# A change to a kernel

A Trainium2 kernel in Tile for eight cores. Each change is traced through the code before it is run; then its result is given, and at the end why.

## The inputs

From the reference program:

~~~python
kernel_name = 'mk_adaln_d1_jaxref_r2_9c056e'
~~~

The reference program's inputs, by name, type and shape, before any split over the cores:

~~~text
L0_attn_x: bfloat16 [8, 1024, 512]
L0_attn_wq: bfloat16 [4, 512, 128]
L0_attn_wk: bfloat16 [4, 512, 128]
L0_attn_wv: bfloat16 [4, 512, 128]
L0_attn_wo: bfloat16 [512, 512]
L0_ffn_W1: bfloat16 [512, 2048]
L0_ffn_b1: bfloat16 [2048]
L0_ffn_W2: bfloat16 [2048, 512]
L0_ffn_b2: bfloat16 [512]
L0_c: bfloat16 [8, 512]
L0_wmod: bfloat16 [512, 3072]
~~~

## The kernel

This version passes the check below.

~~~python
import numpy as np
import ml_dtypes
from concourse import bass, mybir
from concourse.libnrt import (
    PhysicalAddress,
    get_dma_mask_from_physical,
    logical_to_physical_core_id,
)
AF = mybir.ActivationFunctionType
ALU = mybir.AluOpType
AX = mybir.AxisListType
BF = mybir.dt.bfloat16
F32 = mybir.dt.float32
I32 = mybir.dt.int32
P = 128
T, D, NH, DH, INTER = 1024, 512, 4, 128, 2048
RC_LO, RC_HI = 1e-25, 1e20
NT = T // P
ALL = ("core_a", "core_b", "hbm")
POOL = mybir.EngineType.Pool
PE = mybir.EngineType.PE
ACT = mybir.EngineType.Activation
DVE = mybir.EngineType.DVE
SP = mybir.EngineType.SP
def input_shard_spec():
    return {"L0_attn_x": (ALL, None, None), "L0_c": (ALL, None)}
def _rope_tables():
    half = 32
    dims = np.arange(half, dtype=np.float32)
    freqs = np.power(np.float32(10000.0), -dims / np.float32(half)).astype(np.float32)
    rad = np.arange(T, dtype=np.float32)[None, :] * freqs[:, None]
    tab = np.stack([np.cos(rad), np.sin(rad)], axis=1)
    tab = np.tile(tab, (4, 1, 1))
    return np.ascontiguousarray(tab.astype(ml_dtypes.bfloat16))
def kernel(tc, ins, outs):
    nc = tc.nc
    x_in, c_in = ins["L0_attn_x"], ins["L0_c"]
    out = outs[0]
    tab_dram = nc.inline_tensor(_rope_tables(), name="rope_tab")
    per = tc.sbuf_pool(name="per", bufs=1)
    psum = tc.psum_pool(name="psum", bufs=1)
    with per as per, psum as psum:
        def pt(shape, dt, tag, bufs, name=None):
            return psum.tile(shape, dt, tag=tag, bufs=bufs, name=name or tag)
        def mm_tile():
            return pt([P, 512], F32, "mm", 3)
        x_sb = per.tile([P, NT, D], BF, name="x_sb")
        wo_sb = per.tile([P, NH, D], BF, name="wo_sb")
        w1_sb = per.tile([P, 4, INTER], BF, name="w1_sb")
        w2_sb = per.tile([P, 16, D], BF, name="w2_sb")
        b1_raw = per.tile([P, 16], BF, name="b1_raw")
        b1_sb = per.tile([P, 16], F32, name="b1_sb")
        b2_sb = per.tile([P, D], BF, name="b2_sb")
        ident = per.tile([P, P], BF, name="ident")
        ones = per.tile([P, P], BF, name="ones")
        modc = per.tile([P, 24], F32, name="modc")
        gaB = per.tile([P, D], BF, name="gaB")
        gbB = per.tile([P, D], BF, name="gbB")
        b2g = per.tile([P, D], F32, name="b2g")
        x1 = per.tile([P, NT, D], F32, name="x1")
        oT = per.tile([P, NH, T], BF, name="oT")
        out_sb = per.tile([P, NT, D], BF, name="out_sb")
        early = tc.sbuf_pool(name="early", bufs=1)
        with early as early:
            w_raw = early.tile([P, 2, NH, 4, DH], BF, tag="PT", bufs=2, name="w_raw")
            wk_raw, wq_raw = w_raw[:, 0], w_raw[:, 1]
            wv_raw = early.tile([P, NH, 4, DH], BF, name="wv_raw")
            wmod = [per.tile([P, 4, D], BF, tag="hT", bufs=2, name="wmod0"), early.tile([P, 4, D], BF, tag="PT", bufs=2, name="wmod1")]
            c_sb = early.tile([P, 4], BF, name="c_sb")
            tab = early.tile([P, 2, T], BF, name="tab")
            xv = x_in[0].rearrange("(t p) d -> p t d", p=P)
            wmv = ins["L0_wmod"].rearrange("(p k) n -> p k n", k=4)
            def load_w(raw, nm, eng):
                eng.dma_start(out=raw, in_=ins[nm].rearrange("h (p k) e -> p h k e", k=4))
            nc.sync.dma_start(out=x_sb[:, 0:1, :], in_=xv[:, 0:1, :])
            nc.sync.dma_start(out=c_sb[:], in_=c_in[0].rearrange("(p k) -> p k", k=4))
            nc.sync.dma_start(out=x_sb[:, 1:2, :], in_=xv[:, 1:2, :])
            nc.sync.dma_start(out=x_sb[:, 2:4, :], in_=xv[:, 2:4, :])
            nc.sync.dma_start(out=wmod[0][:], in_=wmv[:, :, 0:D])
            nc.sync.dma_start(out=wmod[1][:], in_=wmv[:, :, D : 2 * D])
            load_w(wv_raw[:], "L0_attn_wv", nc.sync)
            load_w(wk_raw, "L0_attn_wk", nc.sync)
            nc.sync.dma_start(out=tab[:, :, 0:512], in_=tab_dram[:, :, 0:512])
            nc.sync.dma_start(out=x_sb[:, 4:8, :], in_=xv[:, 4:8, :])
            load_w(wq_raw, "L0_attn_wq", nc.sync)
            nc.sync.dma_start(out=tab[:, :, 512:1024], in_=tab_dram[:, :, 512:1024])
            wmod2 = per.tile([P, 4, 4 * D], BF, tag="hT", bufs=2, name="wmod2")
            nc.sync.dma_start(out=wmod2[:], in_=wmv[:, :, 2 * D : 6 * D])
            nc.sync.dma_start(out=wo_sb[:], in_=ins["L0_attn_wo"].rearrange("(h p) n -> p h n", p=P))
            nc.sync.dma_start(out=b1_raw[:], in_=ins["L0_ffn_b1"].rearrange("(p m) -> p m", m=16))
            nc.sync.dma_start(out=b2_sb[:], in_=ins["L0_ffn_b2"][:].unsqueeze(0).broadcast_to([P, D]))
            nc.sync.dma_start(out=w1_sb[:], in_=ins["L0_ffn_W1"].rearrange("(k p) n -> p k n", p=P))
            nc.sync.dma_start(out=w2_sb[:], in_=ins["L0_ffn_W2"].rearrange("(p m) n -> p m n", m=16))
            nc.gpsimd.memset(ones[:], 1.0)
            nc.gpsimd.affine_select(
                out=ident[:], in_=ones[:], pattern=[[1, P]], compare_op=ALU.is_equal,
                fill=0.0, base=0, channel_multiplier=-1,
            )
            warm = per.tile([P, 512], BF, name="warm")
            nc.gpsimd.memset(warm[:], 1.0)
            eps = early.tile([P, 1], F32, name="eps")
            nc.vector.memset(eps[:], 1e-5)
            junk = early.tile([P, 2], F32, name="junk")
            def warm_up(n):
                mp = mm_tile()
                for _ in range(n):
                    nc.tensor.matmul(mp[:], lhsT=warm[:, 0:P], rhs=warm[:], start=True, stop=True)
            sc = early.tile([P, 4], F32, name="sc")
            sc2 = early.tile([P, 4, 2], BF, name="sc2")
            def silu_c():
                nc.gpsimd.tensor_scalar(out=sc[:], in0=sc[:], scalar1=1.0, scalar2=None, op0=ALU.add)
                nc.vector.reciprocal(out=sc[:], in_=sc[:])
                nc.gpsimd.tensor_tensor(out=sc[:], in0=c_sb[:], in1=sc[:], op=ALU.mult)
                nc.gpsimd.tensor_copy(out=sc2[:, :, 0], in_=sc[:])
                nc.gpsimd.tensor_tensor(out=sc2[:, :, 1], in0=sc[:], in1=sc2[:, :, 0], op=ALU.subtract)
            def mod_cols(mp, src, col0, strided, b0, nblk):
                for b in range(b0, b0 + nblk):
                    for k in range(4):
                        if strided:
                            lhsT = src[:, k, b % 4 : b % 4 + 4 * (P - 1) + 1 : 4]
                        else:
                            lhsT = src[:, k, col0 + b * P : col0 + (b + 1) * P]
                        nc.tensor.matmul(
                            mp[:, 2 * b : 2 * b + 2], lhsT=lhsT, rhs=sc2[:, k, :],
                            start=k == 0, stop=k == 3,
                        )
            def mod_reduce(mp, dst0, nblk):
                nc.vector.tensor_reduce(
                    out=modc[:, dst0 : dst0 + nblk],
                    in_=mp[:, 0 : 2 * nblk].rearrange("p (b two) -> p b two", two=2),
                    axis=AX.X, op=ALU.add,
                )
            def newton(var, v, y, a):
                nc.vector.tensor_scalar(out=v, in0=var, scalar1=1e-5, scalar2=None, op0=ALU.add)
                nc.vector.tensor_scalar(
                    out=y.bitcast(I32), in0=v.bitcast(I32), scalar1=1, scalar2=None, op0=ALU.logical_shift_right)
                nc.vector.tensor_scalar(
                    out=y.bitcast(I32), in0=y.bitcast(I32), scalar1=-1.0, scalar2=float(0x5F3759DF),
                    op0=ALU.mult, op1=ALU.add,
                )
                for _ in range(2):
                    nc.vector.tensor_tensor(out=a, in0=y, in1=y, op=ALU.mult)
                    nc.vector.tensor_tensor(out=a, in0=a, in1=v, op=ALU.mult)
                    nc.vector.tensor_scalar(out=a, in0=a, scalar1=-0.5, scalar2=1.5, op0=ALU.mult, op1=ALU.add)
                    nc.vector.tensor_tensor(out=y, in0=y, in1=a, op=ALU.mult)
            def ln_stats(pool, src_fn, n, tag):
                mv = pool.tile([P, n, 2], F32, tag=tag + "mv", bufs=2, name=tag + "mv")
                for i in range(n):
                    st = pool.tile([P, 6], F32, tag=tag + "st", bufs=4, name=tag + "st")
                    nc.vector.bn_stats(out=st[:], in_=src_fn(i))
                    nc.vector.bn_aggr(out=mv[:, i, :], in_=st[:])
                v = pool.tile([P, n], F32, tag=tag + "v", bufs=2, name=tag + "v")
                y = pool.tile([P, n], F32, tag=tag + "y", bufs=2, name=tag + "y")
                a = pool.tile([P, n], F32, tag=tag + "a", bufs=2, name=tag + "a")
                newton(mv[:, :, 1], v[:], y[:], a[:])
                return mv, y
            def ln_apply(dst, src, mv, y, i):
                nc.vector.tensor_scalar(
                    out=dst, in0=src, scalar1=mv[:, i, 0:1], scalar2=y[:, i : i + 1],
                    op0=ALU.subtract, op1=ALU.mult,
                )
            xnT = per.tile([P, 4, T], BF, tag="xh", bufs=1, name="xnT")
            QT = early.tile([P, NH, T], BF, name="QT")
            KT = early.tile([P, NH, T], BF, name="KT")
            V = early.tile([P, NT, NH, DH + 2], BF, name="V")
            nc.gpsimd.memset(V[:, :, :, DH : DH + 1], 1.0)
            xns1 = {}
            mv1 = early.tile([P, NT, 2], F32, name="mv1")
            sd1 = early.tile([P, NT], F32, name="sd1")
            rs1 = early.tile([P, NT], F32, name="rs1")
            nb1 = early.tile([P, NT], F32, name="nb1")
            for g in range(2):
                xns1[g] = [per.tile([P, D], BF, tag="xn2", bufs=4, name="xn") for _ in range(4)]
            st1 = {}
            def ln1_bn(t):
                st1[t] = early.tile([P, 6], F32, tag="l1st", bufs=4, name="l1st")
                nc.vector.bn_stats(out=st1[t][:], in_=x_sb[:, t, :])
            def ln1_ag(t):
                nc.vector.bn_aggr(out=mv1[:, t, :], in_=st1[t][:])
            def ln1_sd(t0, t1):
                nc.scalar.activation(sd1[:, t0:t1], mv1[:, t0:t1, 1], AF.Sqrt, bias=eps[:, 0:1])
            def ln1_rs(t0, t1):
                nc.vector.reciprocal(out=rs1[:, t0:t1], in_=sd1[:, t0:t1])
            def ln1_apply(t, by_act):
                dst = xns1[t // 4][t % 4][:]
                if by_act:
                    nc.scalar.activation(
                        dst, x_sb[:, t, :], AF.Identity, bias=nb1[:, t : t + 1], scale=rs1[:, t : t + 1])
                else:
                    nc.vector.tensor_scalar(
                        out=dst, in0=x_sb[:, t, :], scalar1=mv1[:, t, 0:1], scalar2=rs1[:, t : t + 1],
                        op0=ALU.subtract, op1=ALU.mult,
                    )
            def ln1_tps():
                return [pt([P, 2, 512], BF, "tr", 1), pt([P, 2, 512], BF, "s", 2)]
            def ln1_transpose(g, tps, order=(0, 1, 2, 3)):
                for i in order:
                    for k in range(4):
                        nc.tensor.transpose(
                            tps[k // 2][:, k % 2, i * P : (i + 1) * P], xns1[g][i][:, k : k + 4 * (P - 1) + 1 : 4],
                            ident[:],
                        )
            def ln1_evac(g, tps, parts=1):
                w = 512 // parts
                for part in range(parts):
                    for kk in range(2):
                        for k2 in range(2):
                            k = kk * 2 + k2
                            c0 = part * w
                            dst = xnT[:, k, g * 512 + c0 : g * 512 + c0 + w]
                            src = tps[kk][:, k2, c0 : c0 + w]
                            if kk == 0:
                                nc.vector.tensor_scalar(
                                    out=dst, in0=src, scalar1=modc[:, 4 + k : 5 + k], scalar2=modc[:, k : k + 1],
                                    op0=ALU.mult, op1=ALU.add,
                                )
                            else:
                                nc.scalar.activation(
                                    dst, src, AF.Identity, bias=modc[:, k : k + 1], scale=modc[:, 4 + k : 5 + k])
            wk_s = early.tile([P, 4, 4, P], BF, name="wk_s")
            wq_s = early.tile([P, 4, 4, P], BF, name="wq_s")
            def reorder(dst, raw, eng):
                for s in range(2):
                    eng.tensor_copy(
                        out=dst[:, :, s, :].rearrange("p k (h e) -> p k h e", h=NH),
                        in_=raw[:, :, :, s * 32 : s * 32 + 32].rearrange("p h k e -> p k h e"),
                    )
                for s in range(2):
                    eng.tensor_copy(
                        out=dst[:, :, 2 + s, :].rearrange("p k (h e) -> p k h e", h=2),
                        in_=raw[:, 2 * s : 2 * s + 2, :, 64:128].rearrange("p h k e -> p k h e"),
                    )
            def rope(dst, eo, g):
                gs = slice(g * 512, (g + 1) * 512)
                e, o = eo
                cs, sn = tab[:, 0, gs], tab[:, 1, gs]
                pr = [early.tile([P, 512], BF, tag="pr%d" % j, bufs=2, name="pr") for j in range(4)]
                nc.vector.tensor_tensor(out=pr[0][:], in0=e[:], in1=cs, op=ALU.mult)
                nc.vector.tensor_tensor(out=pr[1][:], in0=o[:], in1=sn, op=ALU.mult)
                nc.gpsimd.tensor_tensor(out=pr[2][:], in0=e[:], in1=sn, op=ALU.mult)
                nc.gpsimd.tensor_tensor(out=pr[3][:], in0=o[:], in1=cs, op=ALU.mult)
                for r, (a, b, op) in enumerate(((0, 1, ALU.subtract), (2, 3, ALU.add))):
                    for h in range(NH):
                        hs = slice(32 * h, 32 * h + 32)
                        nc.vector.tensor_tensor(
                            out=dst[32 * r : 32 * r + 32, h, gs], in0=pr[a][hs, :], in1=pr[b][hs, :], op=op)
            def qk_units(dst, w, g):
                gs = slice(g * 512, (g + 1) * 512)
                eo = []
                for s in range(4):
                    mp = mm_tile()
                    for k in range(4):
                        nc.tensor.matmul(mp[:], lhsT=w[:, k, s, :], rhs=xnT[:, k, gs], start=k == 0, stop=k == 3)
                    if s < 2:
                        t = early.tile([P, 512], BF, tag="eo%d" % s, bufs=2, name="eo")
                        nc.scalar.copy(t[:], mp[:])
                        eo.append(t)
                    else:
                        for h2 in range(2):
                            nc.scalar.copy(dst[64:128, 2 * (s - 2) + h2, gs], mp[64 * h2 : 64 * h2 + 64, :])
                    yield
                    if s == 1:
                        rope(dst, eo, g)
            def v_units(g):
                for t in range(4 * g, 4 * g + 4):
                    mp = mm_tile()
                    for k in range(4):
                        nc.tensor.matmul(
                            mp[:].rearrange("p (h e) -> p h e", h=NH), lhsT=xnT[:, k, t * P : (t + 1) * P],
                            rhs=wv_raw[:, :, k, :], start=k == 0, stop=k == 3,
                        )
                    nc.scalar.copy(V[:, t, :, 0:DH], mp[:].rearrange("p (h e) -> p h e", h=NH))
                    yield
            o_tiles = {}
            PTs = {}
            rcs = early.tile([P, 2 * NT * NH // 2], F32, name="rcs")
            okt = early.tile([P, NT * NH], F32, name="okt")
            okm = early.tile([P, 1], F32, name="okm")
            okb = early.tile([P, 1], BF, name="okb")
            flag = early.tile([1, 1], I32, name="flag")
            def safe_flag():
                nc.vector.tensor_scalar(out=okt[:], in0=rcs[:], scalar1=RC_LO, scalar2=None, op0=ALU.is_ge)
                nc.vector.scalar_tensor_tensor(
                    out=okt[:], in0=rcs[:], scalar=RC_HI, in1=okt[:], op0=ALU.is_le, op1=ALU.mult)
                nc.vector.tensor_reduce(out=okm[:], in_=okt[:], axis=AX.X, op=ALU.min)
                nc.vector.tensor_copy(out=okb[:], in_=okm[:])
                op = pt([P, 2, DH + 2], F32, "o", 2)
                nc.tensor.matmul(op[0:1, 0, 0:1], lhsT=okb[:], rhs=ones[:, 0:1], start=True, stop=True)
                nc.vector.tensor_scalar(
                    out=flag[:], in0=op[0:1, 0, 0:1], scalar1=P - 0.5, scalar2=None, op0=ALU.is_lt)
            def attn_true_max(g):
                for h in range(NH):
                    for ii in range(4):
                        t = 4 * g + ii
                        n = (t + 1) * P
                        sb = early.tile([P, T], F32, tag="PT", bufs=2, name="sb")
                        pb = early.tile([P, 2, T], BF, tag="PT", bufs=2, name="pb")
                        for c0 in range(0, n, 512):
                            w = min(512, n - c0)
                            mp = mm_tile()
                            nc.tensor.matmul(
                                mp[:, 0:w], lhsT=QT[:, h, t * P : n], rhs=KT[:, h, c0 : c0 + w], start=True, stop=True)
                            nc.scalar.copy(sb[:, c0 : c0 + w], mp[:, 0:w])
                        nc.gpsimd.affine_select(
                            out=sb[:, t * P : n], in_=sb[:, t * P : n], pattern=[[-1, P]],
                            compare_op=ALU.is_ge, fill=-1e30 * DH, base=0, channel_multiplier=1,
                        )
                        mx = early.tile([P, 1], F32, tag="mx", bufs=2, name="mx")
                        nc.vector.reduce_max(out=mx[:], in_=sb[:, 0:n], axis=AX.X)
                        nc.vector.tensor_scalar(out=mx[:], in0=mx[:], scalar1=-1.0 / DH, scalar2=None, op0=ALU.mult)
                        nc.scalar.activation(pb[:, 0, 0:n], sb[:, 0:n], AF.Exp, scale=1.0 / DH, bias=mx[:, 0:1])
                        tp = pt([P, NT, P], BF, "tr", 1)
                        for j in range(t + 1):
                            nc.tensor.transpose(tp[:, j, :], pb[:, 0, j * P : (j + 1) * P], ident[:])
                        nc.vector.tensor_copy(
                            out=pb[:, 1, 0:n], in_=tp[:, 0 : t + 1, :].rearrange("p j q -> p (j q)"))
                        op = pt([P, 2, DH + 2], F32, "o", 2)
                        for j in range(t + 1):
                            nc.tensor.matmul(
                                op[:, 0, 0 : DH + 1], lhsT=pb[:, 1, j * P : (j + 1) * P], rhs=V[:, j, h, 0 : DH + 1],
                                start=j == 0, stop=j == t,
                            )
                        rc = early.tile([P, 1], F32, tag="rc", bufs=2, name="rc")
                        nc.vector.reciprocal(out=rc[:], in_=op[:, 0, DH : DH + 1])
                        nc.vector.tensor_scalar(
                            out=o_tiles[g][:, ii, h * DH : (h + 1) * DH], in0=op[:, 0, 0:DH], scalar1=rc[:, 0:1],
                            scalar2=None, op0=ALU.mult,
                        )
            def attn_s(g, h, after=None):
                PT = early.tile([P, NT, 512], BF, tag="PT", bufs=2, name="PT")
                PTs[g, h] = PT
                for j in range(4 * g + 4):
                    i0 = max(j * P, g * 512)
                    lo = i0 - g * 512
                    sp = pt([P, 512], F32, "s", 2)
                    nc.tensor.matmul(
                        sp[:, lo:512], lhsT=KT[:, h, j * P : (j + 1) * P], rhs=QT[:, h, i0 : (g + 1) * 512],
                        start=True, stop=True,
                    )
                    nc.scalar.activation(PT[:, j, lo:512], sp[:, lo:512], AF.Exp, scale=1.0 / DH)
                    if j >= 4 * g:
                        nc.gpsimd.affine_select(
                            out=PT[:, j, lo : lo + P], in_=PT[:, j, lo : lo + P], pattern=[[1, P]],
                            compare_op=ALU.is_ge, fill=0.0, base=0, channel_multiplier=-1,
                        )
                    if after is not None and j == 4 * g + 3:
                        after(h)
                    yield
            def attn_pv(g, h):
                PT = PTs[g, h]
                for ip in range(2):
                    op = pt([P, 2, DH + 2], F32, "o", 2)
                    for i2 in range(2):
                        ii = ip * 2 + i2
                        n = 4 * g + ii + 1
                        for j in range(n):
                            nc.tensor.matmul(
                                op[:, i2, 0 : DH + 1], lhsT=PT[:, j, ii * P : (ii + 1) * P], rhs=V[:, j, h, 0 : DH + 1],
                                start=j == 0, stop=j == n - 1,
                            )
                            if g == 1 and j == 3:
                                yield
                        if i2 == 0:
                            yield
                    c = 4 * (2 * g + ip) + h
                    rc = rcs[:, 2 * c : 2 * c + 2].unsqueeze(2)
                    nc.vector.reciprocal(out=rc, in_=op[:, :, DH : DH + 1])
                    nc.vector.tensor_tensor(
                        out=o_tiles[g][:, 2 * ip : 2 * ip + 2, h * DH : (h + 1) * DH], in0=op[:, :, 0:DH],
                        in1=rc.broadcast_to([P, 2, DH]), op=ALU.mult,
                    )
                    yield
            def attn_out_units(g):
                for i in range(5):
                    if i < 4:
                        t = 4 * g + i
                        tp = pt([P, NH, P], BF, "tr", 1)
                        for h in range(NH):
                            nc.tensor.transpose(tp[:, h, :], o_tiles[g][:, i, h * DH : (h + 1) * DH], ident[:])
                        if g == 0:
                            nc.vector.tensor_copy(out=oT[:, :, t * P : (t + 1) * P], in_=tp[:])
                        else:
                            nc.scalar.copy(oT[:, :, t * P : (t + 1) * P], tp[:])
                        yield
                    if i > 0:
                        t = 4 * g + i - 1
                        mp = mm_tile()
                        for h in range(NH):
                            nc.tensor.matmul(
                                mp[:], lhsT=oT[:, h, t * P : (t + 1) * P], rhs=wo_sb[:, h, :],
                                start=h == 0, stop=h == NH - 1,
                            )
                        nc.vector.tensor_tensor(out=x1[:, t, :], in0=mp[:], in1=x_sb[:, t, :], op=ALU.add)
                        yield
            xns2 = {}
            def ln2_norm(g):
                mv, y = ln_stats(per, lambda i: x1[:, g * 4 + i, :], 4, "l2")
                xns2[g] = []
                for i in range(4):
                    xn = per.tile([P, D], BF, tag="xn2", bufs=4, name="xn2")
                    ln_apply(xn[:], x1[:, g * 4 + i, :], mv, y, i)
                    xns2[g].append(xn)
            def ln2_units(g):
                for kk in range(2):
                    tp = pt([P, 2, 512], BF, "tr", 1)
                    for k2 in range(2):
                        k = kk * 2 + k2
                        for i in range(4):
                            nc.tensor.transpose(
                                tp[:, k2, i * P : (i + 1) * P], xns2[g][i][:, k * P : (k + 1) * P], ident[:])
                    for k2 in range(2):
                        k = kk * 2 + k2
                        nc.vector.tensor_scalar(
                            out=h2T[:, k, g * 512 : (g + 1) * 512], in0=tp[:, k2, :], scalar1=modc[:, 16 + k : 17 + k],
                            scalar2=modc[:, 12 + k : 13 + k], op0=ALU.mult, op1=ALU.add,
                        )
                    yield
            hTs = {}
            def ffn1_units(g):
                if g not in hTs:
                    hTs[g] = per.tile([P, 16, 512], BF, tag="hT", bufs=2, name="hT")
                hT = hTs[g]
                for m in range(16):
                    mp = mm_tile()
                    for k in range(4):
                        nc.tensor.matmul(
                            mp[:], lhsT=w1_sb[:, k, m : m + 16 * (P - 1) + 1 : 16], rhs=h2T[:, k, g * 512 : (g + 1) * 512],
                            start=k == 0, stop=k == 3,
                        )
                    if m % 2 == 0 and (g == 1 or m >= 6):
                        nc.scalar.activation(hT[:, m, :], mp[:], AF.Relu, bias=b1_sb[:, m : m + 1])
                    else:
                        nc.vector.tensor_scalar(
                            out=hT[:, m, :], in0=mp[:], scalar1=b1_sb[:, m : m + 1], scalar2=0.0, op0=ALU.add, op1=ALU.max
                        )
                    yield
            def ffn2_units(t, c0, c1):
                hT = hTs[t // 4]
                i = t % 4
                mp = mm_tile()
                for m in range(16):
                    nc.tensor.matmul(
                        mp[:, 0 : c1 - c0], lhsT=hT[:, m, i * P : (i + 1) * P], rhs=w2_sb[:, m, c0:c1],
                        start=m == 0, stop=m == 15,
                    )
                    if m % 4 == 3 and m < 15:
                        yield
                nc.vector.tensor_tensor(
                    out=out_sb[:, t, c0:c1], in0=mp[:, 0 : c1 - c0], in1=x1[:, t, c0:c1], op=ALU.add)
                yield
            def gate_prep(col0, nm):
                g = early.tile([P, 4], F32, tag="gt", bufs=2, name="gt")
                m = early.tile([P, 4], F32, tag="gm", bufs=2, name="gm")
                src = modc[:, col0 : col0 + 4]
                nc.vector.scalar_tensor_tensor(out=m[:], in0=src, scalar=-1.0, in1=src, op0=ALU.mult, op1=ALU.max)
                nc.vector.tensor_scalar(out=m[:], in0=m[:], scalar1=0.25, scalar2=None, op0=ALU.max)
                nc.vector.tensor_scalar(out=g[:], in0=src, scalar1=0.0, scalar2=2.0, op0=ALU.is_ge, op1=ALU.mult)
                nc.vector.scalar_tensor_tensor(out=g[:], in0=g[:], scalar=-1.0, in1=m[:], op0=ALU.add, op1=ALU.mult)
                dg = early.tile([P, 4, P], BF, tag="dg", bufs=2, name="dg")
                for kk in range(4):
                    nc.vector.tensor_scalar(
                        out=dg[:, kk, :], in0=ident[:], scalar1=g[:, kk : kk + 1], scalar2=None, op0=ALU.mult)
                return dg
            def gate_unit(dg, dst):
                mp = mm_tile()
                nc.tensor.matmul(
                    mp[:], lhsT=ones[:], rhs=dg[:].rearrange("p k e -> p (k e)"), start=True, stop=True)
                nc.scalar.copy(dst[:], mp[:])
                yield
            def run(*gens):
                for g in gens:
                    for _ in g:
                        pass
            def chain(*gens):
                for g in gens:
                    yield from g
            def merge(main, fill, ratio):
                acc = 0.0
                for _ in main:
                    acc += ratio
                    while acc >= 1.0:
                        next(fill, None)
                        acc -= 1.0
            def attn_units(g, after=None):
                prev = None
                for h in range(NH):
                    pv = attn_pv(g, prev) if prev is not None else iter(())
                    for _ in attn_s(g, h, after):
                        next(pv, None)
                        yield
                    for _ in pv:
                        yield
                    prev = h
                yield from attn_pv(g, prev)
            def w2_scale(m, eng):
                eng.tensor_tensor(out=w2_sb[:, m, :], in0=w2_sb[:, m, :], in1=gbB[:], op=ALU.mult)
            def add_b2g(t):
                nc.gpsimd.tensor_tensor(out=x1[:, t, :], in0=x1[:, t, :], in1=b2g[:], op=ALU.add)
            h2T = per.tile([P, 4, T], BF, tag="xh", bufs=1, name="h2T")
            o_tiles[0] = early.tile([P, 4, D], BF, name="o0")
            o_tiles[1] = early.tile([P, 4, D], BF, name="o1")
            with tc.manual_schedule(engines={PE, ACT, DVE, POOL}):
                nc.scalar.activation(junk[:, 0:1], eps[:], AF.Exp)
                nc.scalar.activation(sc[:], c_sb[:], AF.Exp, scale=-1.0)
                nc.scalar.activation(junk[:, 1:2], eps[:], AF.Sqrt)
                warm_up(13)
                ln1_bn(0)
                silu_c()
                ln1_bn(1)
                ln1_ag(0)
                ln1_ag(1)
                ln1_bn(2)
                ln1_sd(0, 2)
                ln1_bn(3)
                ln1_rs(0, 2)
                ln1_ag(2)
                nc.vector.scalar_tensor_tensor(
                    out=nb1[:, 0:2], in0=mv1[:, 0:2, 0], scalar=-1.0, in1=rs1[:, 0:2], op0=ALU.mult, op1=ALU.mult)
                ln1_ag(3)
                ln1_sd(2, 4)
                ln1_apply(0, True)
                ln1_apply(1, False)
                ln1_rs(2, 4)
                ln1_apply(2, False)
                ln1_apply(3, False)
                mp = mm_tile()
                tps = ln1_tps()
                mod_cols(mp, wmod[0], 0, True, 0, 4)
                ln1_transpose(0, tps, (1, 0))
                mod_cols(mp, wmod[1], 0, True, 4, 4)
                ln1_transpose(0, tps, (2, 3))
                warm_up(2)
                nc.scalar.activation(junk[:, 0:1], junk[:, 0:1], AF.Exp)
                mod_reduce(mp, 0, 8)
                nc.vector.tensor_scalar(out=modc[:, 4:8], in0=modc[:, 4:8], scalar1=1.0, scalar2=None, op0=ALU.add)
                ln1_evac(0, tps, 2)
                reorder(wk_s, wk_raw, nc.vector)
                run(v_units(0))
                for t in range(4, 8):
                    ln1_bn(t)
                for t in range(4, 8):
                    ln1_ag(t)
            with tc.manual_schedule(engines={PE, POOL}):
                reorder(wq_s, wq_raw, nc.gpsimd)
                newton(mv1[:, 4:8, 1], sd1[:, 4:8], rs1[:, 4:8], nb1[:, 4:8])
                for t in range(4, 8):
                    ln1_apply(t, False)
                run(qk_units(KT, wk_s, 0))
                q0 = qk_units(QT, wq_s, 0)
                next(q0)
                next(q0)
                tps = ln1_tps()
                ln1_transpose(1, tps)
                ln1_evac(1, tps)
                run(q0)
                mp = mm_tile()
                mod_cols(mp, wmod2, 0, False, 0, 16)
                k1 = qk_units(KT, wk_s, 1)
                next(k1)
                next(k1)
                dgs = {}
                def prep_units():
                    mod_reduce(mp, 8, 16)
                    nc.vector.tensor_scalar(
                        out=modc[:, 16:20], in0=modc[:, 16:20], scalar1=1.0, scalar2=None, op0=ALU.add)
                    dga = gate_prep(8, "ga")
                    dgb = gate_prep(20, "gb")
                    yield from gate_unit(dga, gaB)
                    yield from gate_unit(dgb, gbB)
                kq1 = chain(k1, qk_units(QT, wq_s, 1), prep_units(), v_units(1))
                merge(attn_units(0), kq1, 8 / 19)
                for h in range(NH):
                    nc.vector.tensor_tensor(out=wo_sb[:, h, :], in0=wo_sb[:, h, :], in1=gaB[:], op=ALU.mult)
                nc.gpsimd.tensor_copy(out=b1_sb[:], in_=b1_raw[:])
                nc.gpsimd.tensor_tensor(out=b2g[:], in0=b2_sb[:], in1=gbB[:], op=ALU.mult)
                def after(h):
                    for m in range(2 * h, 2 * h + 2):
                        w2_scale(m, nc.gpsimd)
                a1 = attn_units(1, after)
                merge(kq1, a1, 2.0)
                merge(attn_out_units(0), a1, 1.0)
                ln2_norm(0)
                for _ in range(12):
                    next(a1, None)
                merge(ln2_units(0), a1, 2.0)
                f0 = ffn1_units(0)
                merge(a1, f0, 0.5)
                next(f0)
                next(f0)
                for m in range(8, 16):
                    w2_scale(m, nc.vector)
                merge(attn_out_units(1), f0, 0.5)
                ln2_norm(1)
                for t in range(4):
                    add_b2g(t)
                next(f0)
                safe_flag()
                unsafe = nc.values_load(
                    flag[0:1, 0:1], engines=[PE, ACT, DVE, POOL], min_val=0, max_val=1,
                    skip_runtime_bounds_check_because="the flag is the result of a comparison, 0 or 1",
                )
                run(f0)
                run(ffn2_units(0, 0, D))
                f21 = ffn2_units(1, 0, D)
                merge(ln2_units(1), f21, 2.0)
                run(f21)
                for t in range(4, NT):
                    add_b2g(t)
            with tc.If(unsafe != 0, preferred_fallthrough_block=False):
                for g in range(2):
                    attn_true_max(g)
                    run(attn_out_units(g))
                    ln2_norm(g)
                    run(ln2_units(g))
                    for t in range(4 * g, 4 * g + 4):
                        add_b2g(t)
                    if g == 0:
                        run(ffn1_units(0))
                        run(ffn2_units(0, 0, D))
                        run(ffn2_units(1, 0, D))
        late = tc.sbuf_pool(name="late", bufs=1)
        with late as late:
            gath = late.tile([P, NT, 7, D], BF, name="gath")
            chunks = [(t, 0, 512) for t in range(7)] + [(7, 0, 256), (7, 256, 512)]
            with tc.collective(
                replica_groups=[list(range(8))], shared_outs=[gath[:]], sems=len(chunks)
            ) as cc:
                ov = out.rearrange("b (t p) d -> p t b d", p=P)
                n_arr = sum(
                    bin(get_dma_mask_from_physical(
                        logical_to_physical_core_id(r, 0, trn_type="TRN2"),
                        logical_to_physical_core_id(0, 0, trn_type="TRN2"))).count("1")
                    for r in range(1, 8)
                )
                def send(ci):
                    t, c0, c1 = chunks[ci]
                    for arm in tc.SwitchCoreId([POOL, SP], n=256):
                        lg = arm.logical
                        r = lg % 8
                        if r == 0:
                            nc.sync.dma_start(out=ov[:, t, 0, c0:c1], in_=out_sb[:, t, c0:c1])
                            if ci == 0:
                                cc.wait_entry_barrier(synchronizes=[])
                            cc.wait_inc(cc.sems[ci], n_arr, acquire=[gath[:, t, :, c0:c1]])
                            nc.sync.dma_start(out=ov[:, t, 1:8, c0:c1], in_=gath[:, t, :, c0:c1])
                        else:
                            dst_ph = logical_to_physical_core_id(lg - r, arm.node_id_4, trn_type="TRN2")
                            pa = PhysicalAddress.from_phys(dst_ph)
                            cc.remote_dma(
                                gath[:, t, r - 1, c0:c1], out_sb[:, t, c0:c1], remote_sem=cc.sems[ci],
                                pid=pa.pnc, routing_id=pa.rid,
                                dma_engine_mask=get_dma_mask_from_physical(arm.pa.phys, dst_ph),
                            )
                with tc.manual_schedule(engines={PE}):
                    run(ffn1_units(1))
                    run(ffn2_units(2, 0, D))
                for ci in range(2):
                    send(ci)
                for ci in range(2, len(chunks)):
                    if ci > 2:
                        with tc.manual_schedule(engines={PE}):
                            run(ffn2_units(*chunks[ci]))
                    send(ci)
~~~

## The check

Each version is built for the chip and then run in the instruction-level simulator with its race detector on. The run must end, and the outputs must be finite and agree with the reference within bounds. A version can fail by a data race, a semaphore race, a deadlock, NaN or inf, wrong values, a read of memory that it has not written, or a refusal by the build. The simulator fills memory that was never written with NaN and refuses most reads of bytes that still belong to an earlier tile. Tile gives a tile its slot at its first write; tiles of one tag take their slots in the order in which the code first writes them, while other ready work may be reordered; a deadlock over slots is found when the kernel is built.

## Change 1, to the kernel above

~~~diff
--- before.py
+++ after.py
@@ -288,44 +288,86 @@
                 nc.tensor.matmul(op[0:1, 0, 0:1], lhsT=okb[:], rhs=ones[:, 0:1], start=True, stop=True)
                 nc.vector.tensor_scalar(
                     out=flag[:], in0=op[0:1, 0, 0:1], scalar1=P - 0.5, scalar2=None, op0=ALU.is_lt)
-            def attn_true_max(g):
-                for h in range(NH):
-                    for ii in range(4):
-                        t = 4 * g + ii
-                        n = (t + 1) * P
-                        sb = early.tile([P, T], F32, tag="PT", bufs=2, name="sb")
-                        pb = early.tile([P, 2, T], BF, tag="PT", bufs=2, name="pb")
-                        for c0 in range(0, n, 512):
-                            w = min(512, n - c0)
+            def redo_with_true_max(mp_f21):
+                fa = early.tile([P, 2, T], F32, tag="PT", bufs=2, name="fa")
+                fb = early.tile([P, 2, T], BF, tag="PT", bufs=2, name="fb")
+                sb, rel, pb, pbT = fa[:, 0, :], fa[:, 1, :], fb[:, 0, :], fb[:, 1, :]
+                sm = early.tile([P, 12], F32, name="sm")
+                row0, mx, rc, y, v, a = (sm[:, i : i + 1] for i in range(6))
+                st, mv = sm[:, 6:12], early.tile([P, 2], F32, name="smv")
+                o = o_tiles[0][:, 0, :]
+                oTt = oT[:, :, 0:P]
+                nc.gpsimd.iota(rel, pattern=[[1, T]], base=0, channel_multiplier=-1, allow_small_or_imprecise_dtypes=True)
+                nc.vector.memset(row0, 0.0)
+                with tc.For_i(0, NT, 1) as t:
+                    ts = bass.ds(t * P, P)
+                    t1 = bass.ds(t, 1)
+                    with tc.For_i(0, NH, 1) as h:
+                        h1 = bass.ds(h, 1)
+                        nc.vector.tensor_scalar(
+                            out=sb, in0=rel, scalar1=row0, scalar2=-1e30 * DH, op0=ALU.is_gt, op1=ALU.mult)
+                        for c in range(2):
+                            cs = slice(c * 512, (c + 1) * 512)
                             mp = mm_tile()
                             nc.tensor.matmul(
-                                mp[:, 0:w], lhsT=QT[:, h, t * P : n], rhs=KT[:, h, c0 : c0 + w], start=True, stop=True)
-                            nc.scalar.copy(sb[:, c0 : c0 + w], mp[:, 0:w])
-                        nc.gpsimd.affine_select(
-                            out=sb[:, t * P : n], in_=sb[:, t * P : n], pattern=[[-1, P]],
-                            compare_op=ALU.is_ge, fill=-1e30 * DH, base=0, channel_multiplier=1,
-                        )
-                        mx = early.tile([P, 1], F32, tag="mx", bufs=2, name="mx")
-                        nc.vector.reduce_max(out=mx[:], in_=sb[:, 0:n], axis=AX.X)
-                        nc.vector.tensor_scalar(out=mx[:], in0=mx[:], scalar1=-1.0 / DH, scalar2=None, op0=ALU.mult)
-                        nc.scalar.activation(pb[:, 0, 0:n], sb[:, 0:n], AF.Exp, scale=1.0 / DH, bias=mx[:, 0:1])
+                                mp[:].unsqueeze(1), lhsT=QT[:, h1, ts].rearrange("p a q -> p (a q)"), rhs=KT[:, h1, cs],
+                                start=True, stop=True)
+                            nc.vector.tensor_tensor(out=sb[:, cs], in0=sb[:, cs], in1=mp[:], op=ALU.add)
+                        nc.vector.reduce_max(out=mx, in_=sb, axis=AX.X)
+                        nc.vector.tensor_scalar(out=mx, in0=mx, scalar1=-1.0 / DH, scalar2=None, op0=ALU.mult)
+                        nc.scalar.activation(pb, sb, AF.Exp, scale=1.0 / DH, bias=mx)
                         tp = pt([P, NT, P], BF, "tr", 1)
-                        for j in range(t + 1):
-                            nc.tensor.transpose(tp[:, j, :], pb[:, 0, j * P : (j + 1) * P], ident[:])
-                        nc.vector.tensor_copy(
-                            out=pb[:, 1, 0:n], in_=tp[:, 0 : t + 1, :].rearrange("p j q -> p (j q)"))
+                        for j in range(NT):
+                            nc.tensor.transpose(tp[:, j, :], pb[:, j * P : (j + 1) * P], ident[:])
+                        nc.vector.tensor_copy(out=pbT, in_=tp[:].rearrange("p j q -> p (j q)"))
                         op = pt([P, 2, DH + 2], F32, "o", 2)
-                        for j in range(t + 1):
+                        for j in range(NT):
                             nc.tensor.matmul(
-                                op[:, 0, 0 : DH + 1], lhsT=pb[:, 1, j * P : (j + 1) * P], rhs=V[:, j, h, 0 : DH + 1],
-                                start=j == 0, stop=j == t,
+                                op[:, 0:1, 0 : DH + 1], lhsT=pbT[:, j * P : (j + 1) * P], rhs=V[:, j, h1, 0 : DH + 1],
+                                start=j == 0, stop=j == NT - 1,
                             )
-                        rc = early.tile([P, 1], F32, tag="rc", bufs=2, name="rc")
-                        nc.vector.reciprocal(out=rc[:], in_=op[:, 0, DH : DH + 1])
+                        nc.vector.reciprocal(out=rc, in_=op[:, 0, DH : DH + 1])
                         nc.vector.tensor_scalar(
-                            out=o_tiles[g][:, ii, h * DH : (h + 1) * DH], in0=op[:, 0, 0:DH], scalar1=rc[:, 0:1],
-                            scalar2=None, op0=ALU.mult,
-                        )
+                            out=o[:, bass.ds(h * DH, DH)], in0=op[:, 0, 0:DH], scalar1=rc, scalar2=None, op0=ALU.mult)
+                    nc.vector.tensor_scalar(out=row0, in0=row0, scalar1=float(P), scalar2=None, op0=ALU.add)
+                    tp = pt([P, NH, P], BF, "tr", 1)
+                    for h in range(NH):
+                        nc.tensor.transpose(tp[:, h, :], o[:, h * DH : (h + 1) * DH], ident[:])
+                    nc.vector.tensor_copy(out=oTt, in_=tp[:])
+                    mp = mm_tile()
+                    for h in range(NH):
+                        nc.tensor.matmul(mp[:], lhsT=oTt[:, h, :], rhs=wo_sb[:, h, :], start=h == 0, stop=h == NH - 1)
+                    x1t = fa[:, 0, 0:D]
+                    nc.vector.tensor_tensor(
+                        out=x1t.unsqueeze(1), in0=mp[:].unsqueeze(1), in1=x_sb[:, t1, :], op=ALU.add)
+                    nc.vector.bn_stats(out=st, in_=x1t)
+                    nc.vector.bn_aggr(out=mv[:], in_=st)
+                    newton(mv[:, 1:2], v, y, a)
+                    nc.vector.tensor_scalar(
+                        out=o, in0=x1t, scalar1=mv[:, 0:1], scalar2=y, op0=ALU.subtract, op1=ALU.mult)
+                    tp = pt([P, NH, P], BF, "tr", 1)
+                    for k in range(4):
+                        nc.tensor.transpose(tp[:, k, :], o[:, k * P : (k + 1) * P], ident[:])
+                    for k in range(4):
+                        nc.vector.tensor_scalar(
+                            out=h2T[:, k, ts], in0=tp[:, k, :], scalar1=modc[:, 16 + k : 17 + k],
+                            scalar2=modc[:, 12 + k : 13 + k], op0=ALU.mult, op1=ALU.add,
+                        )
+                    nc.vector.tensor_tensor(
+                        out=x1[:, t1, :], in0=x1t.unsqueeze(1), in1=b2g[:].unsqueeze(1), op=ALU.add)
+                hT = hTs[0]
+                with tc.For_i(0, 16, 1) as m:
+                    mp = mm_tile()
+                    for k in range(4):
+                        nc.tensor.matmul(
+                            mp[:], lhsT=w1_sb[:, k, bass.ds(m, P, 16)], rhs=h2T[:, k, 0:512], start=k == 0, stop=k == 3)
+                    nc.vector.tensor_scalar(
+                        out=hT[:, bass.ds(m, 1), :], in0=mp[:].unsqueeze(1), scalar1=b1_sb[:, bass.ds(m, 1)], scalar2=0.0,
+                        op0=ALU.add, op1=ALU.max)
+                run(ffn2_units(0, 0, D))
+                for m in range(8):
+                    nc.tensor.matmul(
+                        mp_f21[:], lhsT=hT[:, m, P : 2 * P], rhs=w2_sb[:, m, :], start=m == 0, stop=False)
             def attn_s(g, h, after=None):
                 PT = early.tile([P, NT, 512], BF, tag="PT", bufs=2, name="PT")
                 PTs[g, h] = PT
@@ -434,10 +476,12 @@
                             out=hT[:, m, :], in0=mp[:], scalar1=b1_sb[:, m : m + 1], scalar2=0.0, op0=ALU.add, op1=ALU.max
                         )
                     yield
+            f2_psum = {}
             def ffn2_units(t, c0, c1):
                 hT = hTs[t // 4]
                 i = t % 4
                 mp = mm_tile()
+                f2_psum[t] = mp
                 for m in range(16):
                     nc.tensor.matmul(
                         mp[:, 0 : c1 - c0], lhsT=hT[:, m, i * P : (i + 1) * P], rhs=w2_sb[:, m, c0:c1],
@@ -596,28 +640,17 @@
                 next(f0)
                 safe_flag()
                 unsafe = nc.values_load(
-                    flag[0:1, 0:1], engines=[PE, ACT, DVE, POOL], min_val=0, max_val=1,
+                    flag[0:1, 0:1], min_val=0, max_val=1,
                     skip_runtime_bounds_check_because="the flag is the result of a comparison, 0 or 1",
                 )
                 run(f0)
                 run(ffn2_units(0, 0, D))
                 f21 = ffn2_units(1, 0, D)
-                merge(ln2_units(1), f21, 2.0)
-                run(f21)
+                merge(ln2_units(1), f21, 1.0)
                 for t in range(4, NT):
                     add_b2g(t)
             with tc.If(unsafe != 0, preferred_fallthrough_block=False):
-                for g in range(2):
-                    attn_true_max(g)
-                    run(attn_out_units(g))
-                    ln2_norm(g)
-                    run(ln2_units(g))
-                    for t in range(4 * g, 4 * g + 4):
-                        add_b2g(t)
-                    if g == 0:
-                        run(ffn1_units(0))
-                        run(ffn2_units(0, 0, D))
-                        run(ffn2_units(1, 0, D))
+                redo_with_true_max(f2_psum[1])
         late = tc.sbuf_pool(name="late", bufs=1)
         with late as late:
             gath = late.tile([P, NT, 7, D], BF, name="gath")
@@ -652,6 +685,7 @@
                                 dma_engine_mask=get_dma_mask_from_physical(arm.pa.phys, dst_ph),
                             )
                 with tc.manual_schedule(engines={PE}):
+                    run(f21)
                     run(ffn1_units(1))
                     run(ffn2_units(2, 0, D))
                 for ci in range(2):
~~~

### Trace

1. The hunks, in order.
 - `attn_true_max` goes and `redo_with_true_max(mp_f21)` arrives. It uses tag "PT" (`fa`, `fb`), the small tiles `sm` and `smv`, PSUM tags mm/tr/o, three `For_i` loops with register offsets, and writes `oT`, `h2T`, `x1`, `hTs[0]`, `out_sb` and `mp_f21`.
 - `f2_psum[t] = mp` records the PSUM tile of each `ffn2_units` call.
 - `values_load` loses `engines=[PE, ACT, DVE, POOL]`.
 - The merge ratio for `f21` goes from 2.0 to 1.0 and `run(f21)` leaves the main block.
 - The `If` body becomes `redo_with_true_max(f2_psum[1])`.
 - `run(f21)` moves to the head of the PE block inside the collective.

2. How far is `f21` at the `If`? `ln2_units(1)` yields twice (kk = 0, 1). With ratio 1.0 each yield gives one `next(f21)`. `ffn2_units` yields after m = 3, 7 and 11. The first `next` issues m = 0..3 with `start=m == 0`; the second issues 4..7. `f21` stops after m = 7. The later `run(f21)` issues 8..15, with stop at 15, then the DVE add into `out_sb[:, 1]`. On the ordinary path all sixteen terms are summed once.

3. What does the `If` do to that partial sum? Its last loop issues m = 0..7 with `lhsT=hT[:, m, P : 2 * P]` (i = 1) and start at m = 0. Per the Trainium skill's PSUM page, a `first_mm` clears the written-bits of the bank and overwrites, so the old eight terms vanish and the redone eight replace them. `run(f21)` then adds 8..15 from the redone `hT`. On the chip both routes leave the tile at the same stage.

4. Is `f2_psum[1]` set by then? The assignment runs in the generator's first `next`, during the merge, before the `If` argument is evaluated. `f2_psum[0]` is rewritten by the redo's own t = 0 call; the key 1 stays.

5. Does the held mm tile starve the three mm slots? It occupies one slot from the merge until the collective block. In between, the ordinary path writes no further mm tile. Inside the `If`, each mm tile is written, read by DVE and finished before much else: the inner loop has c = 0, 1, then one tile for the output projection, one per m, one for t = 0. Two slots suffice if a free one is taken rather than a strict rotation. The unchanged code has such a hold in the order of its code: the modulation `mp` is written by `mod_cols`, and then k1 (four units) and the QT units (four) write eight mm tiles before `mod_reduce(mp, 8, 16)`. One tile traced over eight others fits there. Banks: 3 + 1 + 2 + 2 = 8, unchanged.

6. Could another matmul clear the held bank's bits? The held tile owns its 2 KiB bank, and every other mm, tr, o or s tile has its own. `ln2_units(1)` transposes into "tr". The group may stay open over the `If` without another tile's matmul changing its bits.

7. Are `f21`'s operands alive later? `hTs[0]` and `w2_sb`, `x1`, `out_sb` come from `per`, which stays open around `late`; `psum` too. Tag hT has two slots: wmod0/wmod2 are finished, so `hTs[0]` and `hTs[1]` take both. `hTs[1]` is first written by `run(ffn1_units(1))`, after `run(f21)`, and does not displace `hTs[0]`. `ffn2_units(1)` reads `x1[:, 1]` after `add_b2g(1)`, which was traced earlier.

8. Does `send(1)` read `out_sb[:, 1]` before it is written? `run(f21)` writes it in the PE block, ahead of `for ci in range(2): send(ci)`. The dependency on that DVE add is tracked by tile access.

9. PT slots: `fa` is 2·1024·4 = 8192 bytes, `fb` 4096; the slot maximum is already 8192 (`PT`, `w_raw`). Two live tiles, two slots, and attention's last PT readers precede them. `sm` takes 48 bytes and `smv` 8, while the `mx` and `rc` tags go. No growth of note.

10. Operand shapes inside the loops.
 - `mp[:].unsqueeze(1)` is [128,1,512], `KT[:, h1, cs]` [128,1,512], and `QT[:, h1, ts]` folded is [128,128].
 - `op[:, 0:1, 0:129]` matches `V[:, j, h1, 0:129]`.
 - `bass.ds(m, P, 16)` ends at 15 + 16·127 = 2047, inside 2048.
 - For t = 7, `ts` is 896..1023.
 - Each DVE add has at most one PSUM input, GpSimd only writes `rel` in SBUF, and PE outputs go to PSUM. An 8×128 bf16 transpose tile is exactly 2048 bytes.

11. First reads. `row0` is memset; `rel` is written by iota; `sb` by the mask op before the add; `mx`, `rc`, `st`, `mv`, `v`, `y`, `a` each before use; `pb` whole, `pbT` whole. `fb` and `smv` get their first write inside a loop although created outside; all their accesses are in that loop, so each trip rewrites before reading. `h2T`, `wo_sb`, `b2g` and `V` are complete.

12. Meaning of the redo. `rel` = k − p and `row0` = 128t, so keys with k > p + 128t get −1.28e32, finite, and exp gives 0. Row max is taken over masked scores. `x1t` feeds the norm before b2g is added, and `x1[:, t1]` is overwritten rather than added twice. The FFN redo covers tokens 0..511 only; chunk 1 is finished, and the later chunks are computed, after the `If`. Complete.

13. Does any engine lack the register? The removed `engines` list widens the load; the dynamic loops with their barrier over five engines now sit inside the `If`, so SP also takes the branch on a loaded value. The wider load closes a mismatch rather than opening one.

14. Does the build accept `scalar1=b1_sb[:, bass.ds(m, 1)]`, a pointer scalar at a register offset, and `For_i` nested in `If`? The Trainium skill does not say. The shape is legal ([128,1] fp32). This is the residual doubt, since the branch is built even when it is not taken.

15. Weighing: the riskiest new access is the PSUM tile held half accumulated across the `If`. The count in step 2 (eight terms before, eight after) together with the matching eight-term redo closes the question of its sum on the chip. No printed line yields a race, a stale read or a slot cycle. The remaining risk is a builder refusal over dynamic operands, not supported by a line. The forecast is that the version passes.

Verdict before the run: it passes the check (chance of passing: 72 in 100).

### Result

The version deadlocked.

~~~text
concourse.bass_interp.DeadlockException: Deadlock detected!
Tile mm_1456 (needed by I-1431, BassTileLoopBlock from kernel.py::302) is waiting for a slot of tag 'mm' (without tag= or offset=, a tile's tag is its name) of pool 'psum' (bufs=3); only 1 of that tag's slots is held (by mm_1399), but this control-flow block can't start until as many are free as its body uses.
If the tiles on a line above must be live at the same time, raise bufs= for their tag or give some of them another tag.
Core 0, ins I-1523, BassTileLoopBlock from kernel.py::359 deadlocked waiting for instruction I-1520, InstTensorScalarPtr from kernel.py::352 to complete in instruction I-1523
Core 0, ins I-1523, BassTileLoopBlock from kernel.py::359 deadlocked waiting for instruction I-1521, InstTensorScalarPtr from kernel.py::352 to complete in instruction I-1523
Core 0, ins I-1523, BassTileLoopBlock from kernel.py::359 deadlocked waiting for instruction I-1494, InstMatmult from kernel.py::339 to start in instruction I-1523
Core 0, ins I-1523, BassTileLoopBlock from kernel.py::359 deadlocked waiting for instruction I-1446, BassTileBranchHintPlaceholder from kernel.py::305 to start in instruction I-1523
Core 0, ins I-1523, BassTileLoopBlock from kernel.py::359 deadlocked waiting for instruction I-1435, BassTileBranchHintPlaceholder from kernel.py::302 to start in instruction I-1523
Core 0, ins I-1523, BassTileLoopBlock from kernel.py::359 deadlocked waiting for instruction I-1432, BassTileBranchHintPlaceholder from kernel.py::302 to start in instruction I-1523
Core 0, ins I-1523, BassTileLoopBlock from kernel.py::359 deadlocked waiting for instruction I-1447, BassTileBranchHintPlaceholder from kernel.py::305 to start in instruction I-1523
Core 0, 
~~~

## Trying a fix

The message, cut at its end, puts the wait at the loop block on line 302, `tc.For_i(0, NT, 1)`: `mm_1399` holds one of three `mm` slots, and the block cannot start until its body's whole need is free. Two are free, so the need is three. The code shows three: the inner tiles for c = 0 and c = 1, plus the projection's tile, first written by the matmul on line 339. `mm_1399` is likely `f2_psum[1]`, held because `run(f21)` moved behind the `If`. Step 5 counted tiles live at once. A repair must leave three `mm` slots free, or make the block use fewer. PSUM's eight banks are all assigned, but tag `s` is idle after `attn_s`, and its two slots hold [P, 512] F32 tiles. The line-359 loop uses one `mm` tile.

~~~diff
--- before.py
+++ after.py
@@ -481,5 +481,5 @@
                 hT = hTs[t // 4]
                 i = t % 4
-                mp = mm_tile()
+                mp = pt([P, 512], F32, "s", 2) if t == 1 else mm_tile()
                 f2_psum[t] = mp
                 for m in range(16):
~~~

Only `f21` calls `ffn2_units` with t = 1, so its half-finished sum sits in tag `s` and all three `mm` slots are free at the loop. The merge over `a1` exhausts attention before `f21` starts, and the redo writes no other `s` tile. PSUM stays at 3 + 1 + 2 + 2 = 8 banks. Left open are faults hidden by the deadlock: `fb` first written inside a loop, and the dynamic operands. These weigh moderately. Chance of passing: 80 in 100.

The patched version passed the check.

The run confirms that the build now orders the loops and that the version passes in the simulator; the patched version was not run on a chip. The patch cures the fault for the check: the partial sum still crosses the `If`, in an idle `s` slot, and no part of the change is given up. Whether the redo branch was executed is not printed.

## Why change 1 failed

The rule, as the message puts it for the loop block on line 302, is that this block can't start until as many slots of the tag are free as its body uses, whatever the body holds at any one moment. The held tile is released only after the block, which closes the cycle. Before change 1, `run(f21)` finished ahead of the `If`, and the redo used unrolled Python loops, so no mm tile was held across a `For_i`.

On a chip. The build stops while the instructions are being ordered, so no program exists and nothing reaches a chip.

The trace in hindsight. Step 5 failed. It posed the right question, then concluded "Two slots suffice if a free one is taken rather than a strict rotation", with the modulation `mp` held over eight mm tiles as evidence. That count is right, but those eight tiles stand in straight-line code, where each takes a slot as it comes free. The assumption that a loop body takes its slots in the same way was not checked.

The three tiles that `mm_tile()` gives in one trip of the t loop's body as traced (c = 0, c = 1 and the projection), `bufs` 3 and the tile left open by the new merge ratio were all printed. The statement in step 15 that no printed line yields a slot cycle falls with step 5. The refusal feared in step 14 did not come: the patched version keeps the register-offset pointer scalar and the nested loops, and it builds.

To carry over. When a change leaves a tile unfinished across an `If` or `For_i` that does not itself use it, subtract the held slots from that tag's `bufs` and compare the rest with what the whole block body uses, not with what it holds at one moment; slot reuse seen in straight-line code is no evidence for a loop block.
